# Order of the ScalarE and VectorE reads of the weight-product PSUM banks in the setup phase

A Trainium2 kernel in raw Bass, reviewed for correctness before it was run.

## The reference

~~~python
import numpy as np
import jax
import jax.numpy as jnp
def _softmax(x, axis=-1):
    return jax.nn.softmax(x, axis=axis)
def _gelu(x):
    return jax.nn.gelu(x, approximate=True)
def _silu(x):
    return jax.nn.silu(x)
def _sigmoid(x):
    return jax.nn.sigmoid(x)
def _layernorm(x, axis=-1, eps=1e-5):
    m = jnp.mean(x, axis=axis, keepdims=True)
    v = jnp.var(x, axis=axis, keepdims=True)
    return (x - m) / jnp.sqrt(v + eps)
def _scatter_add(tgt, idx, src, axis=0):
    return tgt.at[idx].add(src)
def _segment_sum(src, seg, n):
    return jax.ops.segment_sum(src, seg, n)
kernel_name = 'mk_adj_resnorm_d1_adj_512_e4be7f'
def setup_inputs(seed: int = 0):
    np.random.seed(seed)
    _w = jnp.asarray
    def _rec_inputs():
        import jax
        import jax.numpy as jnp
        _gk = jax.random.key(seed)
        x = 7.22e-05 + 1 * jax.random.normal(jax.random.fold_in(_gk, 1), (16, 1024, 512), jnp.float32)
        _a = jax.random.bernoulli(jax.random.fold_in(_gk, 2), 0.015625, (1024, 1024))
        _a = jnp.logical_or(_a, jnp.swapaxes(_a, -1, -2))
        _a = jnp.logical_or(_a, jnp.eye(1024, dtype=bool))
        _af = _a.astype(jnp.float32)
        adj = _af
        return x, adj
    x, adj = _rec_inputs()
    def _L0_gnn_setup():
        import jax, jax.numpy as jnp
        import numpy as np
        B, N, D = (8, 2048, 512)
        key = jax.random.key(seed)
        k1, k2, k3, k4, k5 = jax.random.split(key, 5)
        neuron_states = jax.random.normal(k1, (B, N, D), dtype=jnp.float32)
        adjacency = jax.random.randint(k2, (N, N), 0, 2).astype(jnp.float32)
        scale = 1.0 / np.sqrt(D)
        Wq = jax.random.normal(k3, (D, D), dtype=jnp.float32) * scale
        Wk = jax.random.normal(k4, (D, D), dtype=jnp.float32) * scale
        Wv = jax.random.normal(k5, (D, D), dtype=jnp.float32) * scale
        return {'neuron_states': neuron_states, 'adjacency': adjacency, 'Wq': Wq, 'Wk': Wk, 'Wv': Wv}
    _L0_gnn_all = _L0_gnn_setup()
    _L0_gnn_in = {k: v for k, v in _L0_gnn_all.items() if k in ('Wq', 'Wk', 'Wv', )}
    del _L0_gnn_all
    return {
        "x": x,
        "adj": adj,
        "L0_gnn_Wq": _L0_gnn_in["Wq"],
        "L0_gnn_Wk": _L0_gnn_in["Wk"],
        "L0_gnn_Wv": _L0_gnn_in["Wv"],
    }
def reference(x, adj, L0_gnn_Wq, L0_gnn_Wk, L0_gnn_Wv):
    import jax
    import jax.numpy as jnp
    def _L0_gnn_ref(neuron_states, adjacency, Wq, Wk, Wv):
        import jax, jax.numpy as jnp
        import numpy as np
        B, N, D = (8, 2048, 512)
        q = jnp.einsum('bnd,ed->bne', neuron_states, Wq)
        k = jnp.einsum('bnd,ed->bne', neuron_states, Wk)
        v = jnp.einsum('bnd,ed->bne', neuron_states, Wv)
        rel = jnp.einsum('bnd,bmd->bnm', q, k)
        rel = adjacency.T[None, :, :] * rel
        rel = rel / jnp.linalg.norm(rel, axis=2, keepdims=True)
        return jnp.einsum('bnm,bmd->bnd', rel, v)
    x = _layernorm(x + _L0_gnn_ref(x, adj, L0_gnn_Wq, L0_gnn_Wk, L0_gnn_Wv), axis=-1)
    return x
_drawn_inputs = setup_inputs
def setup_inputs(seed=0):
    import zlib
    import numpy as np
    out = dict(_drawn_inputs(seed))
    spreads = {}
    factors = {}
    for name, (base, spread) in spreads.items():
        noise = np.random.default_rng([zlib.crc32(name.encode()), seed]).standard_normal(out[name].shape)
        drawn = base * np.exp(spread * noise) if base else spread * noise
        out[name] = jnp.asarray(drawn.astype(out[name].dtype))
    for name, factor in factors.items():
        out[name] = (out[name] * factor).astype(out[name].dtype)
    return out
~~~

## The kernel before

This version failed with a data race:

~~~text
PsumBankConflict: PSUM bank conflict (core 0): DVE READ(banks) and the earlier Activation READ(banks) both use PSUM bank 4, partitions 0-31, and nothing orders them: the earlier instruction is Activation instruction #17 and engine DVE is only synchronized with Activation instructions through #16. Two engines may not access one 2048-byte PSUM bank within the same 32-partition quadrant at the same time, reads included and whether or not their bytes overlap (here partitions 0-127 on Activation and 0-127 on DVE): the bank is one single-ported RAM per partition and the hardware does not arbitrate. On trn2 the NEFF runs to completion and NRT reports TRAINIUM_NC_ERROR_TYPE_PSUM_COLLISION (NRT_EXEC_COMPLETED_WITH_ERR, code 1004), a colliding read can return corrupted data and a colliding Activation or DVE write is mostly dropped; measured for every pairing of a PE write, an Activation read or write and a DVE read or write in one block, clean across quadrants and across banks. Order the two with a semaphore wait, or put them on different banks. (neuron-cc's scheduler fences such pairs, in a pass concourse does not run; Tile serializes the accesses to each PSUM bank.)
Prior Instruction I-1031 : ACT Activation wait:S[a_done]>=2 out=[dt.float32r@aw_set:[[7168, 128], [1, 512]]] in=[dt.float32@banks_set+2048:[[4096, 128], [512, 2], [1, 256]], 0, 1, 0] func=ActivationFunctionType.Copy  update:S[a_hi_made]++1
[cut]
~~~

Parts that the change does not touch are left out, as marked.

~~~python
from contextlib import ExitStack
import concourse.bass as bass
from concourse import mybir
F32 = mybir.dt.float32
F32R = mybir.dt.float32r
ALU = mybir.AluOpType
ACT = mybir.ActivationFunctionType
AX = mybir.AxisListType
P = 128
BANK = 512
DMA = 16
EPS = 1e-5
X11, X12, X22, S1, S2, S3, S4, X21 = range(8)
B11, B21, B22, T1, T2, T3, T4 = range(7)
LEFT = {1: X11, 2: X12, 3: S4, 4: X22, 5: S1, 6: S2, 7: S3}
RIGHT = {1: B11, 2: B21, 3: B22, 4: T4, 5: T1, 6: T2, 7: T3}
Y_ROUNDS = (1, 5, 2, 6, 4, 7, 3)
S_ROUNDS = (1, 6, 2, 7, 5, 4, 3)
X_PIECES = (X22, X21, X11, X12, S1, S3, S2, S4)
X_SUMS = (S1, S3, S2, S4)
def adjacency_attention_layernorm(nc, x, xT, adj, wq, wk, wvT, a_kept, w_kept, out):
    B, N, D = x.shape
    KD = D // P
    MT = N // P
    HALVES = N // BANK
    Q = 32
    HT = MT // 2
    assert D == BANK and HALVES == 2 and KD == 4 and MT == 8
    Y_COUNT = 14
    S_COUNT = 28
    COPIES = (P // Q) ** 2
    SQRING = 2
    CRING = 3
    RRING = 4
    with ExitStack() as ctx:
        def sb(name, shape, dt):
            return ctx.enter_context(nc.sbuf_tensor(name, shape, dt))
        def sem(name):
            return ctx.enter_context(nc.semaphore(name))
        x_hi = sb("x_hi", [P, 8, 2, BANK], F32R)
        x_lo = sb("x_lo", [P, 8, 2, BANK], F32R)
        yv = sb("yv", [P, 14 * 2 * BANK], F32R)
        aw = sb("aw", [P, 14 * BANK], F32R)
        rel = sb("rel", [P, MT, N], F32)
        scr = sb("scr", [P, 6, N], F32)
        squares = sb("squares", [P, SQRING, BANK], F32)
        square_sum = sb("square_sum", [P, HALVES, BANK], F32)
        res = sb("res", [P, RRING, D], F32)
        block_sums = sb("block_sums", [P, N // Q], F32)
        quad_sums = sb("quad_sums", [P, MT, P // Q], F32)
        norm2 = sb("norm2", [P, MT], F32)
        rnorm = sb("rnorm", [P, MT], F32)
        minus_half = sb("minus_half", [P, MT], F32)
        stats = sb("stats", [P, 6], F32)
        mean_var = sb("mean_var", [P, 2], F32)
        var_eps = sb("var_eps", [P, 1], F32)
        rstd = sb("rstd", [P, 1], F32)
        banks = ctx.enter_context(nc.psum_tensor("banks", [P, 8, BANK], F32))
        bank = [banks[:, i, :] for i in range(8)]
        wqk_loaded = [sem(f"wqk_loaded{k}") for k in range(KD)]
        wv_loaded = sem("wv_loaded")
        x_loaded = [sem(f"x_loaded{n}") for n in range(2)]
        adj_loaded = [sem(f"adj_loaded{m}") for m in range(MT)]
        res_loaded = [sem(f"res_loaded{r}") for r in range(RRING)]
        out_stored = [sem(f"out_stored{r}") for r in range(RRING)]
        a_stored = sem("a_stored")
        w_stored = sem("w_stored")
        a_loaded = sem("a_loaded")
        w_loaded = sem("w_loaded")
        const_set = sem("const_set")
        w_hi_made = sem("w_hi_made")
        w_split = sem("w_split")
        wv_hi_made = sem("wv_hi_made")
        wv_split = sem("wv_split")
        a_done = sem("a_done")
        a12_copied = sem("a12_copied")
        a_sum = sem("a_sum")
        a_hi_made = sem("a_hi_made")
        a_split = sem("a_split")
        x_hi_made = sem("x_hi_made")
        x_split = sem("x_split")
        x_sum = sem("x_sum")
        y_done = sem("y_done")
        y_p1 = sem("y_p1")
        y_w = sem("y_w")
        y_q = sem("y_q")
        y_c11 = sem("y_c11")
        y_c12 = sem("y_c12")
        y_c22 = sem("y_c22")
        y_t1 = sem("y_t1")
        y_t2 = sem("y_t2")
        y_t4 = sem("y_t4")
        y_hi_made = [sem(f"y_hi_made{q}") for q in range(7)]
        y_split = [sem(f"y_split{q}") for q in range(7)]
        s_done = sem("s_done")
        s_p1 = sem("s_p1")
        s_u2 = sem("s_u2")
        s_r = sem("s_r")
        s_c22 = sem("s_c22")
        s_c21 = sem("s_c21")
        s_c12 = sem("s_c12")
        s_m11 = sem("s_m11")
        s_m22 = sem("s_m22")
        s_m21 = sem("s_m21")
        s_m12 = sem("s_m12")
        squared = sem("squared")
        square_added = sem("square_added")
        v_done = sem("v_done")
        v_hi_made = sem("v_hi_made")
        v_split = sem("v_split")
        chunk_hi_made = sem("chunk_hi_made")
        chunk_split = sem("chunk_split")
        o_done = sem("o_done")
        o_taken = sem("o_taken")
        blocks_turned = sem("blocks_turned")
        blocks_summed = sem("blocks_summed")
        quads_placed = sem("quads_placed")
        norm2_made = sem("norm2_made")
        rnorm_made = sem("rnorm_made")
        mean_var_made = sem("mean_var_made")
        var_made = sem("var_made")
        rstd_made = sem("rstd_made")
        normed = sem("normed")
        y_hi = yv[:, 0:14 * BANK].rearrange("p (q d n) -> p q d n", q=7, d=2)
        y_lo = yv[:, 14 * BANK:28 * BANK].rearrange("p (q d n) -> p q d n", q=7, d=2)
        v_hi = yv[:, 0:8 * BANK].rearrange("p (m e) -> p m e", m=MT)
        v_lo = yv[:, 8 * BANK:16 * BANK].rearrange("p (m e) -> p m e", m=MT)
        chunk_hi = [yv[:, (16 + 4 * c) * BANK:(18 + 4 * c) * BANK].rearrange("p (m n) -> p m n", m=MT)
                    for c in range(CRING)]
        chunk_lo = [yv[:, (18 + 4 * c) * BANK:(20 + 4 * c) * BANK].rearrange("p (m n) -> p m n", m=MT)
                    for c in range(CRING)]
        a_hi = aw[:, 0:7 * BANK].rearrange("p (q d e) -> p q d e", q=7, d=2)
        a_lo = aw[:, 7 * BANK:14 * BANK].rearrange("p (q d e) -> p q d e", q=7, d=2)
        wv_hi = aw[:, 0:4 * BANK].rearrange("p (k e) -> p k e", k=KD)
        wv_lo = aw[:, 4 * BANK:8 * BANK].rearrange("p (k e) -> p k e", k=KD)
        adj_slot = {0: 0, 1: 1, 4: 2, 5: 3, 2: 4, 3: 5, 6: 0, 7: 1}
        x_raw = scr[:, 0:4, :]
        def raw_block(n, d):
            return x_raw[:, 2 * d:2 * d + 2, n * BANK:(n + 1) * BANK]
        raw_of = {X11: raw_block(0, 0), X12: raw_block(0, 1), X21: raw_block(1, 0), X22: raw_block(1, 1)}
        raw_of.update({S1: raw_of[X22], S3: raw_of[X21], S2: raw_of[X11], S4: raw_of[X12]})
        x_place = {q: i + 1 for i, q in enumerate(X_PIECES)}
        x_sum_place = {q: i + 1 for i, q in enumerate(X_SUMS)}
        def c11(i):
            return rel[:, i, 0:BANK]
        def c12(i):
            return rel[:, i, BANK:N]
        def c21(i):
            return rel[:, HT + i, 0:BANK]
        def c22(i):
            return rel[:, HT + i, BANK:N]
        y_p1_raw, y_c11_raw, y_b22_raw = [c11(0), c11(1)], [c12(0), c12(1)], [c22(0), c22(1)]
        y_b21_raw, y_t2_raw = [c11(2), c11(3)], [c21(2), c21(3)]
        y_t1_raw, y_t4_raw = [c12(2), c12(3)], [c22(2), c22(3)]
        def adj_of(m, half):
            return scr[:, adj_slot[m], half * BANK:(half + 1) * BANK]
        y_bank = {"a": (bank[0], bank[1]), "b": (bank[2], bank[3]), "c": (bank[4], bank[5])}
        y_into = {1: "a", 2: "a", 3: "a", 4: "b", 5: "b", 6: "c", 7: "c"}
        s_bank = [{"a": (bank[6], bank[7]), "c": (bank[0], bank[1]), "b": (bank[2], bank[3])},
                  {"a": (bank[4], bank[5]), "c": (bank[6], bank[7]), "b": (bank[0], bank[1])}]
        s_into = {1: "a", 2: "a", 3: "b", 5: "b", 4: "c", 6: "c", 7: "c"}
        def v_bank(m):
            return bank[(2 + m) % 8]
        def y_count(b, k, j):
            return b * Y_COUNT + (2 * Y_ROUNDS.index(k) + j + 1)
        def s_count(b, k, i):
            return b * S_COUNT + (14 * (i // 2) + 2 * S_ROUNDS.index(k) + i % 2 + 1)
        square_order = []
        for pair in range(2):
            for block_name in ("m11", "m22", "m21", "m12"):
                square_order += [(block_name, 2 * pair), (block_name, 2 * pair + 1)]
        block_of = {"m11": c11, "m12": c12, "m21": c21, "m22": c22}
        masked_sem = {"m11": s_m11, "m12": s_m12, "m21": s_m21, "m22": s_m22}
        half_of = {"m11": 0, "m21": 0, "m12": 1, "m22": 1}
        firsts = {("m11", 0), ("m22", 0)}
        added_order = [s for s in square_order if s not in firsts]
        ADDED = len(added_order)
        SQUARES = len(square_order)
        xT_v = xT.rearrange("b (k p) n -> b p k n", p=P)
        x_v = x.rearrange("b (t p) d -> b p t d", p=P)
        out_v = out.rearrange("b (t p) d -> b p t d", p=P)
        adj_v = adj.rearrange("(m p) n -> p m n", p=P)
        w_stage = rel[:, :, :].rearrange("p m (a n) -> p (m a) n", n=BANK)
        wq_raw, wv_raw, wk_raw, a_sums = (w_stage[:, KD * i:KD * (i + 1), :] for i in range(4))
        def staged(first):
            return yv[:, first * BANK:(first + KD) * BANK].rearrange("p (i n) -> p i n", n=BANK)
        wq_hi, wv_hi0, wq_lo, wk_hi, wv_lo0, wk_lo = (staged(first) for first in (0, 4, 8, 12, 18, 22))
        w_kept_v = w_kept.rearrange("p (k n) -> p k n", n=BANK)
        def w_v(w):
            return w.rearrange("(k p) d -> p k d", p=P)
        A_BANK = 4
        def a_block(d, e):
            return banks[:, A_BANK + 2 * d:A_BANK + 2 * d + 2, e * 2 * P:(e + 1) * 2 * P]
        def a_sum_block(i):
            return a_sums[:, i, :].rearrange("p (d e) -> p d e", d=2)
        a12_raw = wk_raw[:, 0, :].rearrange("p (d e) -> p d e", d=2)
        a_raw_of = {B11: a_block(0, 0), B21: a_block(1, 0), B22: a_block(1, 1),
                    T1: a_sum_block(0), T2: a_sum_block(1), T3: a_sum_block(2), T4: a_sum_block(3)}
        A_PIECES = (B11, T1, B21, T2, T4, T3, B22)
        A_SUMS = (T1, T3, T2, T4)
        a_place = {q: i + 1 for i, q in enumerate(A_PIECES)}
        a_sum_place = {q: i + 1 for i, q in enumerate(A_SUMS)}
        def cols(i):
            return slice(i * P, (i + 1) * P)
        block = ctx.enter_context(nc.Block())
        @block.sync
        def _(sp):
            def load_adj(m):
                sp.dma_start(scr[:, adj_slot[m], :], adj_v[:, m, :]).then_inc(adj_loaded[m], DMA)
            def load_x(b):
                for n in (1, 0):
                    rows = slice(n * BANK, (n + 1) * BANK)
                    sp.dma_start(x_raw[:, :, rows], xT_v[b, :, :, rows]).then_inc(x_loaded[n], DMA)
            def load_res(b, t):
                sp.dma_start(res[:, t % RRING, :], x_v[b, :, t, :]).then_inc(res_loaded[t % RRING], DMA)
            for k in range(KD):
                sp.dma_start(wq_raw[:, k, :], w_v(wq)[:, k, :]).then_inc(wqk_loaded[k], DMA)
                sp.dma_start(wk_raw[:, k, :], w_v(wk)[:, k, :]).then_inc(wqk_loaded[k], DMA)
            load_x(0)
            for h in range(2):
                sp.dma_start(wv_raw[:, 2 * h:2 * h + 2, :], w_v(wvT)[:, 2 * h:2 * h + 2, :]).then_inc(wv_loaded, DMA)
            load_adj(2)
            load_adj(3)
            for t in range(RRING):
                load_res(0, t)
            sp.wait_ge(wv_split, 2)
            sp.dma_start(w_kept_v[:, 0:KD, :], wv_hi0.bitcast(F32)).then_inc(w_stored, DMA)
            sp.dma_start(w_kept_v[:, KD:2 * KD, :], wv_lo0.bitcast(F32)).then_inc(w_stored, DMA)
            sp.wait_ge(a_split, 7)
            sp.dma_start(a_kept, aw[:, :].bitcast(F32)).then_inc(a_stored, DMA)
            def store(b, t):
                sp.wait_ge(normed, b * MT + (t + 1))
                sp.dma_start(out_v[b, :, t, :], res[:, t % RRING, :]).then_inc(out_stored[t % RRING], DMA)
            def wait_stored(b, t):
                sp.wait_ge(out_stored[t % RRING], b * (2 * DMA) + (t // RRING + 1) * DMA)
            def batch(b, last):
                sp.wait_ge(x_split, b * 8 + 8)
                for m in (0, 1, 4, 5):
                    load_adj(m)
                sp.wait_ge(y_done, b * Y_COUNT + Y_COUNT)
                sp.wait_ge(w_stored, 2 * DMA)
                sp.wait_ge(a_stored, DMA)
                sp.dma_start(aw[:, 0:8 * BANK].bitcast(F32), w_kept).then_inc(w_loaded, DMA)
                sp.wait_ge(s_m12, b * HT + 1)
                load_adj(6)
                sp.wait_ge(s_m12, b * HT + 2)
                load_adj(7)
                if not last:
                    sp.wait_ge(s_m21, b * HT + HT)
                    sp.wait_ge(s_m22, b * HT + HT)
                    load_x(b + 1)
                    sp.wait_ge(s_m12, b * HT + HT)
                    load_adj(2)
                    load_adj(3)
                    sp.wait_ge(v_done, b * MT + MT)
                    sp.dma_start(aw[:, :].bitcast(F32), a_kept).then_inc(a_loaded, DMA)
                for t in range(MT):
                    store(b, t)
                    if t > 0:
                        wait_stored(b, t - 1)
                        if t - 1 < RRING:
                            load_res(b, t - 1 + RRING)
                        elif not last:
                            load_res(b + 1, t - 1 - RRING)
                wait_stored(b, MT - 1)
                if not last:
                    load_res(b + 1, MT - 1 - RRING)
            with sp.Fori(0, B - 1) as b:
                batch(b, False)
            batch(B - 1, True)
        @block.tensor
        def _(pe):
            def product(bank_ap, pairs, first, ready=None):
                on = not first
                for i, ((l_hi, l_lo), (r_hi, r_lo)) in enumerate(pairs):
                    if ready:
                        pe.wait_ge(*ready[i])
                    pe.matmul(bank_ap, l_hi, r_hi, start=first and i == 0, stop=False, skip_group_check=on)
                    pe.matmul(bank_ap, l_hi, r_lo, start=False, stop=False, skip_group_check=on)
                    mm = pe.matmul(bank_ap, l_lo, r_hi, start=False, stop=i == len(pairs) - 1, skip_group_check=on)
                return mm
            for k in range(KD):
                pe.wait_ge(w_split, 2 * k + 2)
                for j in range(KD):
                    l_hi, l_lo = wq_hi[:, k, cols(j)], wq_lo[:, k, cols(j)]
                    into = bank[A_BANK + j]
                    pe.matmul(into, l_hi, wk_hi[:, k, :], start=(k == 0), stop=False)
                    pe.matmul(into, l_hi, wk_lo[:, k, :], start=False, stop=False)
                    mm = pe.matmul(into, l_lo, wk_hi[:, k, :], start=False, stop=(k == KD - 1))
                    if k == KD - 1:
                        mm.then_inc(a_done, 1)
            def y_products(b):
                pe.wait_ge(a_loaded, b * DMA + DMA)
                for k in Y_ROUNDS:
                    left, right = LEFT[k], RIGHT[k]
                    pe.wait_ge(x_split, b * 8 + x_place[left])
                    pe.wait_ge(a_split, a_place[right])
                    if k == 6:
                        pe.wait_ge(a_sum, a_sum_place[T3])
                    for j in range(2):
                        if k == 1:
# ... lines 302 to 312 left out
                        if k == 3:
                            pe.wait_ge(y_c11, b * 2 + (j + 1))
                            pe.wait_ge(y_split[B11], b * 2 + (j + 1))
                        product(y_bank[y_into[k]][j],
                                [((a_hi[:, right, d, cols(j)], a_lo[:, right, d, cols(j)]),
                                  (x_hi[:, left, d, :], x_lo[:, left, d, :])) for d in range(2)],
                                k in (1, 5, 6, 3)).then_inc(y_done, 1)
            def s_products(b, pair):
                for k in S_ROUNDS:
# ... lines 322 to 324 left out
                    for i in (2 * pair, 2 * pair + 1):
# ... lines 326 to 334 left out
                        if k == 5 and pair == 0:
                            pe.wait_ge(y_split[T3], b * 2 + (j + 1))
                        if k == 5 and pair == 1:
                            pe.wait_ge(s_c21, b * HT + (j + 1))
                        if k == 2:
                            pe.wait_ge(s_p1, b * HT + (i + 1))
                        if k == 7:
                            pe.wait_ge(s_u2, b * HT + (i + 1))
                        if k == 4:
                            pe.wait_ge(s_r, b * HT + (i + 1))
                        if k == 3:
                            pe.wait_ge(s_c22, b * HT + (i + 1))
                        product(s_bank[pair][s_into[k]][j],
                                [((x_hi[:, left, d, cols(i)], x_lo[:, left, d, cols(i)]),
                                  (y_hi[:, right, d, :], y_lo[:, right, d, :])) for d in range(2)],
                                k in (1, 6, 5)).then_inc(s_done, 1)
            def v_products(b):
                pe.wait_ge(w_loaded, b * DMA + DMA)
                for m in range(MT):
                    if m < 2:
                        pe.wait_ge(s_c12, b * HT + (m + 1))
                    elif m < 4:
                        pe.wait_ge(s_m11, b * HT + (m + 1))
                    elif m < 6:
                        pe.wait_ge(s_c21, b * HT + (m - 1))
                    else:
                        pe.wait_ge(s_c12, b * HT + (m - 3))
                    blocks = (X11, X12) if m < HT else (X21, X22)
                    product(v_bank(m),
                            [((x_hi[:, blocks[k // 2], k % 2, cols(m % HT)], x_lo[:, blocks[k // 2], k % 2, cols(m % HT)]),
                              (wv_hi[:, k, :], wv_lo[:, k, :])) for k in range(KD)],
                            True).then_inc(v_done, 1)
            def outputs(b):
                for t in range(MT):
                    c = t % CRING
                    if t < 2:
                        pe.wait_ge(v_split, b * MT + (7 + t))
                    pe.wait_ge(chunk_split, b * MT + (t + 1))
                    ready = None
                    if t == 0:
                        ready = [(v_split, b * MT + (m + 1)) for m in range(MT)]
                    product(bank[t],
                            [((chunk_hi[c][:, m, :], chunk_lo[c][:, m, :]), (v_hi[:, m, :], v_lo[:, m, :]))
                             for m in range(MT)], True, ready).then_inc(o_done, 1)
            def batch(b):
                y_products(b)
                s_products(b, 0)
                s_products(b, 1)
                v_products(b)
                outputs(b)
            with pe.Fori(0, B) as b:
                batch(b)
        @block.scalar
        def _(act):
            def x_piece(b, q):
                if q in (X22, X21):
                    act.wait_ge(x_loaded[1], b * DMA + DMA)
                elif q in (X11, X12):
                    act.wait_ge(x_loaded[0], b * DMA + DMA)
                else:
                    act.wait_ge(x_sum, b * 4 + x_sum_place[q])
                act.activation(x_hi[:, q, :, :], raw_of[q], ACT.Copy).then_inc(x_hi_made, 1)
            for k in range(KD):
                act.wait_ge(wqk_loaded[k], 2 * DMA)
                act.activation(wq_hi[:, k, :], wq_raw[:, k, :], ACT.Copy).then_inc(w_hi_made, 1)
                act.activation(wk_hi[:, k, :], wk_raw[:, k, :], ACT.Copy).then_inc(w_hi_made, 1)
            for q in (X22, X21, X11, X12):
                x_piece(0, q)
            def wv_hi_piece(h):
                act.wait_ge(wv_loaded, 2 * DMA)
                act.activation(wv_hi0[:, 2 * h:2 * h + 2, :], wv_raw[:, 2 * h:2 * h + 2, :], ACT.Copy).then_inc(wv_hi_made, 1)
            def a_hi_piece(q):
                if q in A_SUMS:
                    act.wait_ge(a_sum, a_sum_place[q])
                else:
                    act.wait_ge(a_done, 2 if q == B11 else KD)
                act.activation(a_hi[:, q, :, :], a_raw_of[q], ACT.Copy).then_inc(a_hi_made, 1)
            x_piece(0, S1)
            wv_hi_piece(0)
            wv_hi_piece(1)
            act.wait_ge(a_done, 2)
            act.activation(a12_raw, a_block(0, 1), ACT.Copy).then_inc(a12_copied, 1)
            for q in (B11, T1, B21):
                a_hi_piece(q)
            x_piece(0, S3)
            a_hi_piece(T2)
            def y_hi_piece(b, q, j, source):
                act.activation(y_hi[:, q, j, :], source, ACT.Copy).then_inc(y_hi_made[q], 1)
            def y_first(b):
                for j in range(2):
                    act.wait_ge(y_done, y_count(b, 1, j))
                    act.activation(y_p1_raw[j], y_bank["a"][j], ACT.Copy).then_inc(y_p1, 1)
            def y_blocks(b, first):
                for j in range(2):
                    act.wait_ge(y_done, y_count(b, 2, j))
                    act.activation(y_c11_raw[j], y_bank["a"][j], ACT.Copy).then_inc(y_c11, 1)
                    y_hi_piece(b, B11, j, y_bank["a"][j])
                for j in range(2):
                    act.wait_ge(y_done, y_count(b, 4, j))
                    y_hi_piece(b, T3, j, y_bank["b"][j])
                for j in range(2):
                    act.wait_ge(y_t2, b * 2 + (j + 1))
                    y_hi_piece(b, T2, j, y_t2_raw[j])
                if first:
                    act.wait_ge(w_stored, 2 * DMA)
                for j in range(2):
                    act.wait_ge(y_c22, b * 2 + (j + 1))
                    y_hi_piece(b, B22, j, y_b22_raw[j])
                for j in range(2):
                    act.wait_ge(y_c12, b * 2 + (j + 1))
                    y_hi_piece(b, B21, j, y_b21_raw[j])
            def y_t1_block(b, j):
                act.wait_ge(y_t1, b * 2 + (j + 1))
                y_hi_piece(b, T1, j, y_t1_raw[j])
            def y_last_block(b):
                for j in range(2):
                    act.wait_ge(y_t4, b * 2 + (j + 1))
                    y_hi_piece(b, T4, j, y_t4_raw[j])
            def s_copy(b, i):
                act.wait_ge(s_done, s_count(b, 1, i))
                act.activation(c21(i), s_bank[i // 2]["a"][i % 2], ACT.Copy).then_inc(s_p1, 1)
            def square(b, name, i):
                act.wait_ge(masked_sem[name], b * HT + (i + 1))
                if (name, i) in firsts:
                    act.wait_ge(blocks_turned, b * HALVES + (half_of[name] + 1))
                    target = square_sum[:, half_of[name], :]
                else:
                    n = added_order.index((name, i))
                    act.wait_ge(square_added, b * ADDED + (n + 1))
                    target = squares[:, n % SQRING, :]
                act.activation(target, block_of[name](i), ACT.Square).then_inc(squared, 1)
            def chunk(b, t):
                if t < CRING:
                    act.wait_ge(s_done, b * S_COUNT + S_COUNT)
                    for masked in (s_m11, s_m22, s_m21, s_m12):
                        act.wait_ge(masked, b * HT + HT)
                else:
                    act.wait_ge(o_done, b * MT + (t - CRING + 1))
                act.activation(chunk_hi[t % CRING], rel[:, :, cols(t)], ACT.Copy).then_inc(chunk_hi_made, 1)
            def v_piece(b, m):
                act.wait_ge(v_done, b * MT + (m + 1))
                act.activation(v_hi[:, m, :], v_bank(m), ACT.Copy).then_inc(v_hi_made, 1)
            def batch(b, first, last):
                if not first:
                    y_first(b)
                y_blocks(b, first)
                s_copy(b, 0)
                y_t1_block(b, 0)
                s_copy(b, 1)
                y_t1_block(b, 1)
                y_last_block(b)
                for name, i in square_order[0:6]:
                    square(b, name, i)
                s_copy(b, 2)
                s_copy(b, 3)
                for name, i in square_order[6:]:
                    square(b, name, i)
                for m in range(MT):
                    v_piece(b, m)
                    if m in (1, 2):
                        chunk(b, m - 1)
                chunk(b, 2)
                if not last:
                    act.wait_ge(v_done, b * MT + MT)
                for t in range(MT):
                    if not last:
                        for q in {0: (X22, X21), 1: (X11, X12), 2: (S1,), 3: (S3,), 4: (S2,), 5: (S4,)}.get(t, ()):
                            x_piece(b + 1, q)
                    if t + CRING < MT:
                        chunk(b, t + CRING)
            y_first(0)
            x_piece(0, S2)
            for q in (T4, T3, B22):
                a_hi_piece(q)
            x_piece(0, S4)
            batch(0, True, False)
            with act.Fori(1, B - 1) as b:
                batch(b, False, False)
            batch(B - 1, False, True)
        @block.vector
        def _(dve):
            def x_piece(b, q):
                dve.wait_ge(x_hi_made, b * 8 + x_place[q])
                dve.tensor_tensor(x_lo[:, q, :, :], raw_of[q], x_hi[:, q, :, :].bitcast(F32),
                                  ALU.subtract).then_inc(x_split, 1)
            for k in range(KD):
                dve.wait_ge(w_hi_made, 2 * k + 1)
                dve.tensor_tensor(wq_lo[:, k, :], wq_raw[:, k, :], wq_hi[:, k, :].bitcast(F32),
                                  ALU.subtract).then_inc(w_split, 1)
                dve.wait_ge(w_hi_made, 2 * k + 2)
                dve.tensor_tensor(wk_lo[:, k, :], wk_raw[:, k, :], wk_hi[:, k, :].bitcast(F32),
                                  ALU.subtract).then_inc(w_split, 1)
            for q in (X22, X21, X11, X12):
                x_piece(0, q)
            def a_sum_of(q):
                if q == T1:
                    dve.wait_ge(a12_copied, 1)
                    dve.tensor_tensor(a_raw_of[T1], a12_raw, a_block(0, 0), ALU.subtract).then_inc(a_sum, 1)
                if q == T3:
                    dve.wait_ge(a_done, KD)
                    dve.tensor_tensor(a_raw_of[T3], a_block(1, 1), a12_raw, ALU.subtract).then_inc(a_sum, 1)
                if q == T2:
                    dve.wait_ge(a_sum, a_sum_place[T1])
                    dve.tensor_tensor(a_raw_of[T2], a_block(1, 1), a_raw_of[T1], ALU.subtract).then_inc(a_sum, 1)
                if q == T4:
                    dve.wait_ge(a_sum, a_sum_place[T2])
                    dve.tensor_tensor(a_raw_of[T4], a_raw_of[T2], a_block(1, 0), ALU.subtract).then_inc(a_sum, 1)
            def a_lo_piece(q):
                dve.wait_ge(a_hi_made, a_place[q])
                dve.tensor_tensor(a_lo[:, q, :, :], a_raw_of[q], a_hi[:, q, :, :].bitcast(F32),
                                  ALU.subtract).then_inc(a_split, 1)
            x_piece(0, S1)
            a_sum_of(T1)
            a_lo_piece(B11)
            a_sum_of(T3)
            a_lo_piece(T1)
            a_sum_of(T2)
            a_lo_piece(B21)
            a_sum_of(T4)
            a_lo_piece(T2)
            x_piece(0, S3)
            x_piece(0, S2)
            def y_lo_piece(b, q, j, source):
                dve.wait_ge(y_hi_made[q], b * 2 + (j + 1))
                dve.tensor_tensor(y_lo[:, q, j, :], source, y_hi[:, q, j, :].bitcast(F32),
                                  ALU.subtract).then_inc(y_split[q], 1)
            def y_first(b):
                bb = y_bank["b"]
                for j in range(2):
                    dve.wait_ge(y_p1, b * 2 + (j + 1))
                    dve.wait_ge(y_done, y_count(b, 5, j))
                    dve.tensor_tensor(y_b22_raw[j], bb[j], y_p1_raw[j], ALU.add).then_inc(y_w, 1)
            def y_blocks(b, first):
                a, bb, c = y_bank["a"], y_bank["b"], y_bank["c"]
                for j in range(2):
                    y_lo_piece(b, B11, j, a[j])
                if first:
                    dve.wait_ge(wv_split, 2)
                for j in range(2):
                    dve.wait_ge(y_w, b * 2 + (j + 1))
                    dve.wait_ge(y_done, y_count(b, 6, j))
                    dve.tensor_tensor(y_b21_raw[j], c[j], y_b22_raw[j], ALU.add).then_inc(y_q, 1)
                for j in range(2):
                    dve.wait_ge(y_c11, b * 2 + (j + 1))
                    dve.wait_ge(y_hi_made[T3], b * 2 + (j + 1))
                    dve.tensor_tensor(y_t2_raw[j], bb[j], y_c11_raw[j], ALU.add).then_inc(y_t2, 1)
                    y_lo_piece(b, T3, j, bb[j])
                for j in range(2):
                    y_lo_piece(b, T2, j, y_t2_raw[j])
                for j in range(2):
                    dve.wait_ge(y_done, y_count(b, 7, j))
                    dve.tensor_tensor(y_b22_raw[j], c[j], y_b22_raw[j], ALU.add).then_inc(y_c22, 1)
                for j in range(2):
                    dve.wait_ge(y_q, b * 2 + (j + 1))
                    dve.wait_ge(y_done, y_count(b, 3, j))
                    dve.tensor_tensor(y_b21_raw[j], a[j], y_b21_raw[j], ALU.add).then_inc(y_c12, 1)
                for j in range(2):
                    y_lo_piece(b, B21, j, y_b21_raw[j])
            def s_blocks(b, pair, first=False):
                a, bb, c = (s_bank[pair][n] for n in ("a", "b", "c"))
                tiles = (2 * pair, 2 * pair + 1)
                for i in tiles:
                    dve.wait_ge(s_p1, b * HT + (i + 1))
                    dve.wait_ge(s_done, s_count(b, 6, i))
                    dve.tensor_tensor(c12(i), c[i % 2], c21(i), ALU.add).then_inc(s_u2, 1)
                if pair == 0:
                    if first:
                        dve.wait_ge(w_stored, 2 * DMA)
                    for j in range(2):
                        y_lo_piece(b, B22, j, y_b22_raw[j])
                for i in tiles:
                    dve.wait_ge(adj_loaded[i], b * DMA + DMA)
                    dve.wait_ge(s_done, s_count(b, 2, i))
                    dve.tensor_tensor(c11(i), a[i % 2], adj_of(i, 0), ALU.mult).then_inc(s_m11, 1)
                for i in tiles:
                    if pair == 0:
                        dve.wait_ge(y_t1, b * 2 + (i + 1))
                    dve.wait_ge(s_done, s_count(b, 7, i))
                    dve.tensor_tensor(c22(i), c[i % 2], c21(i), ALU.add).then_inc(s_r, 1)
                for i in tiles:
                    dve.wait_ge(s_r, b * HT + (i + 1))
                    dve.wait_ge(s_done, s_count(b, 5, i))
                    dve.tensor_tensor(c22(i), bb[i % 2], c22(i), ALU.add).then_inc(s_c22, 1)
                for i in tiles:
                    dve.wait_ge(s_done, s_count(b, 4, i))
                    dve.tensor_tensor(c21(i), c[i % 2], c21(i), ALU.add).then_inc(s_c21, 1)
                for i in tiles:
# ... lines 622 to 692 left out
            y_first(0)
            for q in (T4, T3, B22):
                a_lo_piece(q)
            x_piece(0, S4)
# ... lines 697 to 701 left out
        def _(pool):
# ... lines 703 to 742 left out
            def y_blocks(b):
                t1_raw(b, 0)
                t1_raw(b, 1)
                y_lo_piece(b, T1, 0, y_t1_raw[0])
                t4_raw(b, 0)
                y_lo_piece(b, T1, 1, y_t1_raw[1])
                t4_raw(b, 1)
                y_lo_piece(b, T4, 0, y_t4_raw[0])
                y_lo_piece(b, T4, 1, y_t4_raw[1])
            def mask22(b, i):
                pool.wait_ge(adj_loaded[HT + i], b * DMA + DMA)
# ... lines 754 to 793 left out
def kernel(x, adj, L0_gnn_Wq, L0_gnn_Wk, L0_gnn_Wv):
# ... lines 795 to 807 left out
    args = [nc.dram_tensor(name, a.shape, mybir.dt.from_np(a.dtype), kind="ExternalInput").ap()
            for name, a in arrays.items()]
    a_kept = nc.dram_tensor("a_kept", (P, 14 * BANK), F32).ap()
    w_kept = nc.dram_tensor("w_kept", (P, 8 * BANK), F32).ap()
    out = nc.dram_tensor("out", x.shape, mybir.dt.from_np(x.dtype), kind="ExternalOutput").ap()
# ... lines 813 to 816 left out
~~~

## The change

The setup forms A = WqᵀWk in PSUM banks 4 to 7, then makes the Strassen–Winograd pieces of A, each split into a high and a low float32r part. The change has ScalarE make its three pieces that come straight from PSUM (B11, B21, B22) one after another, ahead of the summed pieces. VectorE starts its sums on a bank pair only once ScalarE has finished reading that pair. A separate place table, `A_HI`, numbers the high parts in their new order, and the semaphore `a12_copied` is dropped because the wait on B11's high part covers that copy.

~~~diff
--- before.py
+++ after.py
@@ -72,9 +72,8 @@
         w_split = sem("w_split")
         wv_hi_made = sem("wv_hi_made")
         wv_split = sem("wv_split")
         a_done = sem("a_done")
-        a12_copied = sem("a12_copied")
         a_sum = sem("a_sum")
         a_hi_made = sem("a_hi_made")
         a_split = sem("a_split")
         x_hi_made = sem("x_hi_made")
@@ -197,9 +196,11 @@
         a_raw_of = {B11: a_block(0, 0), B21: a_block(1, 0), B22: a_block(1, 1),
                     T1: a_sum_block(0), T2: a_sum_block(1), T3: a_sum_block(2), T4: a_sum_block(3)}
         A_PIECES = (B11, T1, B21, T2, T4, T3, B22)
         A_SUMS = (T1, T3, T2, T4)
+        A_HI = (B11, B21, B22, T1, T2, T4, T3)
         a_place = {q: i + 1 for i, q in enumerate(A_PIECES)}
+        a_hi_place = {q: i + 1 for i, q in enumerate(A_HI)}
         a_sum_place = {q: i + 1 for i, q in enumerate(A_SUMS)}
         def cols(i):
             return slice(i * P, (i + 1) * P)
         block = ctx.enter_context(nc.Block())
@@ -412,10 +413,10 @@
             x_piece(0, S1)
             wv_hi_piece(0)
             wv_hi_piece(1)
             act.wait_ge(a_done, 2)
-            act.activation(a12_raw, a_block(0, 1), ACT.Copy).then_inc(a12_copied, 1)
-            for q in (B11, T1, B21):
+            act.activation(a12_raw, a_block(0, 1), ACT.Copy)
+            for q in (B11, B21, B22, T1):
                 a_hi_piece(q)
             x_piece(0, S3)
             a_hi_piece(T2)
             def y_hi_piece(b, q, j, source):
@@ -503,9 +504,9 @@
                     if t + CRING < MT:
                         chunk(b, t + CRING)
             y_first(0)
             x_piece(0, S2)
-            for q in (T4, T3, B22):
+            for q in (T4, T3):
                 a_hi_piece(q)
             x_piece(0, S4)
             batch(0, True, False)
             with act.Fori(1, B - 1) as b:
@@ -527,21 +528,21 @@
             for q in (X22, X21, X11, X12):
                 x_piece(0, q)
             def a_sum_of(q):
                 if q == T1:
-                    dve.wait_ge(a12_copied, 1)
+                    dve.wait_ge(a_hi_made, a_hi_place[B11])
                     dve.tensor_tensor(a_raw_of[T1], a12_raw, a_block(0, 0), ALU.subtract).then_inc(a_sum, 1)
                 if q == T3:
-                    dve.wait_ge(a_done, KD)
+                    dve.wait_ge(a_hi_made, a_hi_place[B22])
                     dve.tensor_tensor(a_raw_of[T3], a_block(1, 1), a12_raw, ALU.subtract).then_inc(a_sum, 1)
                 if q == T2:
                     dve.wait_ge(a_sum, a_sum_place[T1])
                     dve.tensor_tensor(a_raw_of[T2], a_block(1, 1), a_raw_of[T1], ALU.subtract).then_inc(a_sum, 1)
                 if q == T4:
                     dve.wait_ge(a_sum, a_sum_place[T2])
                     dve.tensor_tensor(a_raw_of[T4], a_raw_of[T2], a_block(1, 0), ALU.subtract).then_inc(a_sum, 1)
             def a_lo_piece(q):
-                dve.wait_ge(a_hi_made, a_place[q])
+                dve.wait_ge(a_hi_made, a_hi_place[q])
                 dve.tensor_tensor(a_lo[:, q, :, :], a_raw_of[q], a_hi[:, q, :, :].bitcast(F32),
                                   ALU.subtract).then_inc(a_split, 1)
             x_piece(0, S1)
             a_sum_of(T1)
~~~

## The check

The check is the build for the chip, then a run in the instruction-level simulator with its race detector on. The run must end, and the outputs must be finite and agree with the reference within bounds. The ways it can end:

A. it passes
B. a data race: two accesses to the same memory (SBUF, PSUM or DRAM) that nothing orders, a PSUM bank conflict among them
C. a semaphore race: a wait that different increments can meet, or an increment or clear that is not ordered with a wait and can change what the wait sees
D. deadlock or hang: instructions wait on each other for ever, whether the build finds the cycle, the simulator stops, or the run times out
E. NaN or inf turns up in an output or on the way
F. wrong values: finite, but they differ from the reference by more than the check allows
G. a read of memory that was never written or still holds another tile's data, or an access out of bounds
H. the build refuses the kernel: no space, an operand or instruction that the hardware rules do not allow, or a check of the builder such as low-precision accumulation
I. the chip stops the program with an error

## The review, before the run

**PSUM banks 4 and 5.** PE writes them, and ScalarE reads them after `act.wait_ge(a_done, 2)`. Those reads are the `a12_raw` copy and B11's high part.
- VectorE's first touch is T1, now behind `dve.wait_ge(a_hi_made, a_hi_place[B11])`, which is 1. Both ScalarE reads are then over.
- Any two engines on one bank and quadrant collide, reads included (the Trainium skill, "PSUM — Partial Sum Buffer"). This wait closes the reported pair.
- While VectorE runs T1 and the low part of B11, ScalarE is on banks 6 and 7. The pairs are disjoint.

**PSUM banks 6 and 7.** ScalarE reads B21 and B22 after `a_done >= KD`.
- VectorE's first touch is T3, behind `a_hi_place[B22]` = 3. T2, B21 low, T4 and B22 low follow in VectorE order.
- After B22, ScalarE's A pieces (T1, T2, T4, T3) come from SBUF.

**`a12_raw` without an increment.** B11 follows it on ScalarE, so B11's increment covers it. The earlier race report counts synchronisation as "through #16", a position in the engine's stream, so reaching #17 includes the copy. Its slot, `wk_raw[:, 0, :]`, is free: `a_done` follows PE's wait for all eight `w_split` increments.

**Counts.**
- ScalarE issues B11, B21, B22, T1, T2, T4, T3, exactly `A_HI`.
- VectorE's low parts go B11, T1, B21, T2, T4, T3, B22, exactly `A_PIECES`, so PE's `a_place` waits on `a_split` still hold.
- VectorE's sums go T1, T3, T2, T4, exactly `A_SUMS`.

**Cycles.**
- T1's sum needs high part 1. ScalarE's T1 needs sum 1, and T1's low part needs high part 4.
- T3's sum needs high part 3, whose own wait is only on `a_done`.
- T2's low part needs high part 5, behind S3 and sum 3. S3 needs only the Pool sums.
- VectorE's S2 needs ScalarE's S2, which follows `y_first(0)`. That needs Y round 1, with X11 and B11 already split. No cycle appears.

**Bank reuse by PE.**
- Y round 6 rewrites banks 4 and 5 after `a_split >= 4`, later than T1 and B11 low. VectorE's own waits carry ScalarE's reads along.
- Banks 6 and 7 are next written by S round 1, after Y round 3 waited for `a_split >= 7`, which includes B22 low.

**SBUF aliases.**
- `y_t2_raw` lies on the slots of T1 and T3. VectorE writes it after their low parts, which waited for the high parts.
- `y_t4_raw` lies on T2 and T4. It needs C12 from round 3, so it comes after all seven splits.
- `a_hi` for B22 is written earlier than before, into a fresh region of `aw`.

**Operands and numerics.** Each of VectorE's four sums has one PSUM input and one SBUF input. The formulas T1 = A12−A11, T3 = A22−A12, T2 = A22−T1 and T4 = T2−A21 are unchanged and match the Winograd form. VectorE's reads of A in PSUM inherit the `a_done` order from ScalarE.

**Least trusted place.** PE opens each batch with `pe.wait_ge(a_loaded, b * DMA + DMA)`, which is 16 at b = 0. The only increment shown is in `sync`, after `v_done` of a batch, for the next one. Batch 0 therefore needs an initial 16 from the omitted Pool code. If none exists, PE stops before Y round 1. The earlier run ended at the bank conflict with ScalarE instruction #17 and gives no evidence either way. The line is outside this change, and the setup around it is written for an in-place first A, so a credit is likely.

The omitted waits of the Y and S phases were not reached by the failed run either. The visible hand-overs there are consistent, for example `y_hi_made[T3]` before VectorE reads bank pair b.

A 0.73, B 0.09, C 0.02, D 0.09, E 0.01, F 0.03, G 0.01, H 0.02, I 0.00

Forecast: A

## The result

The version failed with a data race.

~~~text
RaceCondition: Single-core race (core 0)
WRITE(rel) without proper synchronization with prior op READ(rel) which is DVE instruction #27, but this WRITE is only synchronized with DVE instructions through #26.
Prior Instruction I-1643 : DVE TensorTensor wait:S[a_hi_made]>=7 out=[dt.float32r@aw_set+6144:[[7168, 128], [1, 512]]] in=[dt.float32@rel_set+7168:[[8192, 128], [1, 512]], dt.float32@aw_set+2560:[[7168, 128], [1, 512]]] op=AluOpType.subtract  update:S[a_split]++1
Current Instruction I-1666 : DVE TensorTensor wait:S[y_hi_made5]>=2 out=[dt.float32@rel_set+7168:[[8192, 128], [1, 512]]] in=[dt.float32@banks_set+1536:[[4096, 128], [1, 512]], dt.float32@rel_set+1536:[[8192, 128], [1, 512]]] op=AluOpType.add  update:S[y_t2]++1
~~~

## The repair

A later version passed the same check. Against the failing version:

~~~diff
--- before.py
+++ after.py
@@ -565,18 +565,19 @@
                     dve.wait_ge(y_p1, b * 2 + (j + 1))
                     dve.wait_ge(y_done, y_count(b, 5, j))
                     dve.tensor_tensor(y_b22_raw[j], bb[j], y_p1_raw[j], ALU.add).then_inc(y_w, 1)
             def y_blocks(b, first):
                 a, bb, c = y_bank["a"], y_bank["b"], y_bank["c"]
                 for j in range(2):
                     y_lo_piece(b, B11, j, a[j])
                 if first:
                     dve.wait_ge(wv_split, 2)
+                    dve.wait_ge(a_split, 7)
                 for j in range(2):
                     dve.wait_ge(y_w, b * 2 + (j + 1))
                     dve.wait_ge(y_done, y_count(b, 6, j))
                     dve.tensor_tensor(y_b21_raw[j], c[j], y_b22_raw[j], ALU.add).then_inc(y_q, 1)
                 for j in range(2):
                     dve.wait_ge(y_c11, b * 2 + (j + 1))
                     dve.wait_ge(y_hi_made[T3], b * 2 + (j + 1))
                     dve.tensor_tensor(y_t2_raw[j], bb[j], y_c11_raw[j], ALU.add).then_inc(y_t2, 1)
                     y_lo_piece(b, T3, j, bb[j])
@@ -604,18 +605,19 @@
                     for j in range(2):
                         y_lo_piece(b, B22, j, y_b22_raw[j])
                 for i in tiles:
                     dve.wait_ge(adj_loaded[i], b * DMA + DMA)
                     dve.wait_ge(s_done, s_count(b, 2, i))
                     dve.tensor_tensor(c11(i), a[i % 2], adj_of(i, 0), ALU.mult).then_inc(s_m11, 1)
                 for i in tiles:
                     if pair == 0:
                         dve.wait_ge(y_t1, b * 2 + (i + 1))
+                        dve.wait_ge(y_split[B22], b * 2 + (i + 1))
                     dve.wait_ge(s_done, s_count(b, 7, i))
                     dve.tensor_tensor(c22(i), c[i % 2], c21(i), ALU.add).then_inc(s_r, 1)
                 for i in tiles:
                     dve.wait_ge(s_r, b * HT + (i + 1))
                     dve.wait_ge(s_done, s_count(b, 5, i))
                     dve.tensor_tensor(c22(i), bb[i % 2], c22(i), ALU.add).then_inc(s_c22, 1)
                 for i in tiles:
                     dve.wait_ge(s_done, s_count(b, 4, i))
                     dve.tensor_tensor(c21(i), c[i % 2], c21(i), ALU.add).then_inc(s_c21, 1)
~~~

## Which parts matter

Each of these was run through the same check:

- only the part of the repair at lines 574 to 574 (from `for j in range(2):`) of the failing version: failed with a data race, as before
- only the part of the repair at lines 613 to 613 (from `dve.wait_ge(s_done, s_count(b, 7, i))`) of the failing version: failed with a data race, as before

## Why

**The fault.** Two buffers share the T3 slot in `rel`, and no wait separates VectorE's last read of the old tenant from its write of the new one.

`a_sum_block(2)` is block 12 + 2 = 14 of `w_stage`, so T3 starts at element 14 × 512 = 7168 of a row. `c21(3)` is `rel[:, 7, 0:BANK]`, which starts at 7 × 1024 = 7168. `y_t2_raw` is `[c21(2), c21(3)]`, so `y_t2_raw[1]` lies exactly on T3.

**The two instructions.** Counted from 1 in the printed code, VectorE issues these:
- eight weight low parts, four x low parts and S1 (#1 to #13);
- T1 sum, B11 low, T3 sum, T1 low, T2 sum, B21 low, T4 sum, T2 low (#14 to #21);
- S3, S2 and the two `y_first` adds (#22 to #25);
- T4 low (#26), T3 low (#27), B22 low (#28).

Instruction #27 matches the message: `S[a_hi_made]>=7`, reading `rel_set+7168`. The later write waits for `y_hi_made5>=2`. With T3 = 5 and the wait `b * 2 + (j + 1)`, that is b = 0, j = 1.

**Why only through #26.** The write waits for `y_hi_made[T3]`. ScalarE makes that piece after `y_done` of round 4. Round 4 has `RIGHT[4]` = T4, so PE waited for `a_split` >= 5, and the fifth increment is T4 low, #26. T3 low gives the sixth. PE waits for six only in round 7, which comes after round 4 in `Y_ROUNDS`, and no wait before this write depends on round 7. VectorE's own wait on `y_w` reaches only #25.

**The edit reviewed here.** It leaves VectorE's instruction order and these waits as they were. By reading, the race was already in the earlier version, behind the PSUM conflict that stopped that run first. This was not run separately.

**The repair.** It adds two lines.
- `dve.wait_ge(a_split, 7)`, under `if first:`, makes VectorE wait for completion of all seven low parts, #27 included, before the add. `first` is enough, because the low parts of A are made only in the setup.
- `dve.wait_ge(y_split[B22], b * 2 + (i + 1))` closes a second case of the same kind. `y_b22_raw` is `[c22(0), c22(1)]`. VectorE reads it in `y_lo_piece(b, B22, j, y_b22_raw[j])`, and the `s_r` add then overwrites `c22(i)`. In the printed waits, `s_done` of round 7 leads back, on VectorE, no further than `s_u2`, which VectorE issues before the B22 low parts. This recurs in every batch, so the wait carries `b`.

Both waits are on completion counts of the reads themselves, so they order the accesses; they do not merely silence the check.

The runs of parts decide that both lines are needed: each alone still failed with a data race.

**Not settled.** The messages of the two partial runs are not printed. That the first line alone leaves the `c22` race, and the second alone leaves the printed one, is a reading of the code. Some PE and Pool lines that feed `s_done` and `y_t1` are left out. The PSUM bank conflict is not what stopped this version, and the repaired version passes with the new `A_HI` order.

## On a chip

Harm on a chip is doubtful and nothing shown demonstrates it: this is a write after a read on one in-order engine, with eight VectorE instructions between the two (#28 to #35 by the printed code). The Trainium skill page "VectorE: DVE Perf Modes" measures stale data for a same-engine read after a write with no semaphore, and says one intervening VectorE op removes it; it gives no measurement for a write after an earlier instruction's read. So the check objects to a missing wait, and wrong data is not established.

## The review in hindsight

The review found the right buffer and then let it go. Under SBUF aliases it says: "`y_t2_raw` lies on the slots of T1 and T3. VectorE writes it after their low parts, which waited for the high parts." For T1 the printed waits do order the two; for T3 the word "after" is only program order on VectorE. It was assumed, without a check, that program order on one engine settles a reuse of memory.

The code held a hint against this: `dve.wait_ge(s_r, b * HT + (i + 1))` and `dve.wait_ge(a_sum, a_sum_place[T1])` make VectorE wait on its own increments, there before it reads what it wrote.

The missing step was to carry the count through. The wait on `y_hi_made[T3]` leads to round 4, which waits for `a_place[T4]` = 5, while T3 low is increment 6. All of these lines are printed.

The remark "The visible hand-overs there are consistent" also passed over the printed pair of `y_lo_piece(b, B22, j, y_b22_raw[j])` and the `s_r` add into `c22(i)`.

The place named as least trusted, `a_loaded` in batch 0, was not the fault: the run got past it. The analysis of PSUM banks 4 to 7 and the counts for `A_HI` were not contradicted by the run.

## What to carry to other kernels

When two names share SBUF, check each last read of the old name against the first write of the new one, including pairs on the same engine: here the check asked for a completion wait between two VectorE instructions and did not accept program order. Follow the semaphore chain back to a number and see whether it reaches the increment of that last read; here it stopped at five where six was needed. A run that stops at its first race says nothing about later phases, and after one fault of a kind is found, look for its siblings: the repair here needed two waits, and either alone still failed.
